# A change to a kernel

A Trainium2 kernel in Tile for eight cores. Each change is traced through the code before it is run; then its result is given, and at the end why.

## The inputs

From the reference program:

~~~python
kernel_name = 'mk_adj_preln_d2_adj_r2_860890'
~~~

The reference program's inputs, by name, type and shape, before any split over the cores:

~~~text
x: bfloat16 [2048, 256]
adj: bfloat16 [2048, 2048]
L0_gnn_W: bfloat16 [256, 256]
L0_gnn_attn_l: bfloat16 [256, 1]
L0_gnn_attn_r: bfloat16 [256, 1]
L1_gnn_W1: bfloat16 [256, 64]
L1_gnn_W2: bfloat16 [64, 64]
L1_gnn_W3: bfloat16 [256, 64]
L1_gnn_U1: bfloat16 [2, 256, 256]
L1_gnn_U2: bfloat16 [2, 256, 256]
L1_gnn_U3: bfloat16 [2, 256, 256]
L1_gnn_gamma: bfloat16 [256]
L1_gnn_beta: bfloat16 [256]
~~~

## The kernel

This version passes the check below.

~~~python
import math
import numpy as np
import concourse.bass as bass
from concourse import mybir
from concourse.masks import make_identity
AF = mybir.ActivationFunctionType
OP = mybir.AluOpType
AX = mybir.AxisListType
ET = mybir.EngineType
bf = mybir.dt.bfloat16
f32 = mybir.dt.float32
N_BIS = 8
RANGE = math.log(20480.0)
W = 258
def input_shard_spec():
    eight = ("core_a", "core_b", "hbm")
    return {"x": (eight, None), "adj": (eight, None)}
def kernel(tc, ins, outs):
    nc = tc.nc
    V, S, G, T = nc.vector, nc.scalar, nc.gpsimd, nc.tensor
    S.preload_act_table_set("natural_log_exp_and_others")
    with (
        tc.sbuf_pool(name="p", bufs=1) as p,
        tc.sbuf_pool(name="w2", bufs=2) as w2,
        tc.psum_pool(name="pa", bufs=2) as pa,
    ):
        def mk(shape, dt, name):
            return p.tile(shape, dt, name=name)
        pbs = []
        def bigpool(on):
            if on:
                cm = tc.psum_pool(name="pb", bufs=3)
                pbs.append((cm, cm.__enter__()))
            else:
                pbs.pop()[0].__exit__(None, None, None)
        def big(shape, dt=f32):
            return pbs[-1][1].tile(shape, dt, name="big")
        bigpool(True)
        def sm(shape, dt=f32):
            return pa.tile(shape, dt, name="sm")
        as_, aall = mk([128, 4], f32, "as_"), mk([128, 8, 4], f32, "aall")
        hs, hall = mk([128, 2, W], bf, "hs"), mk([128, 8, 2, W], bf, "hall")
        xs, xall = mk([128, 2, W], bf, "xs"), mk([128, 8, 2, W], bf, "xall")
        xas, xaall = mk([128, 2, W], bf, "xas"), mk([128, 8, 2, W], bf, "xaall")
        ks = [mk([64, 256], bf, "ks%d" % s) for s in range(2)]
        kall = [mk([65, 8, 256], bf, "kall%d" % s) for s in range(2)]
        fbs, fball = mk([128, 2, 512], bf, "fbs"), mk([128, 8, 2, 512], bf, "fball")
        css, csall = mk([128, 16], f32, "css"), mk([128, 16], f32, "csall")
        os_, oall = mk([128, 2, 256], bf, "os_"), mk([128, 8, 2, 256], bf, "oall")
        shared = [t[:] for t in (aall, hall, xall, xaall, fball, csall)] + [k[0:64] for k in kall]
        with (
            tc.manual_schedule(engines={ET.PE, ET.DVE, ET.Activation, ET.Pool}),
            tc.collective(replica_groups=[list(range(8))], shared_outs=shared, sems=8) as cc,
        ):
            sems = list(cc.sems)
            def gather(dst, src):
                waits.append(send(dst, src))
                wait()
            waits = []
            def wait():
                cc.wait_inc(*waits[0][:2], acquire=[waits[0][2]])
                waits.pop(0)
            def send(dst, src):
                sem = sems.pop(0)
                d = dst.rearrange("p r a b -> p r (a b)") if len(dst.shape) == 4 else dst
                s = src.rearrange("p a b -> p (a b)") if len(src.shape) == 3 else src
                n = cc.remote_dma_broadcast_einops(d, s, remote_sem=sem, repeat="R p f -> S p R f")
                return sem, n, dst
            x = mk([128, 2, 256], bf, "x")
            adj = mk([128, 2, 2048], bf, "adj")
            Ws = mk([128, 2, 256], bf, "Ws")
            alr = mk([128, 2, 2], bf, "alr")
            W1, W3 = mk([128, 2, 64], bf, "W1"), mk([128, 2, 64], bf, "W3")
            Wm2 = mk([64, 64], bf, "Wm2")
            gam, bet = mk([128, 256], bf, "gam"), mk([128, 256], bf, "bet")
            U = [mk([128, 2, 2, 256], bf, "U%d" % k) for k in range(3)]
            ld = nc.sync.dma_start
            ld(out=x[:], in_=ins["x"].rearrange("(t p) d -> p t d", p=128))
            ld(out=Ws[:], in_=ins["L0_gnn_W"].rearrange("(b p) o -> p b o", p=128))
            for k, nm in enumerate(("L0_gnn_attn_l", "L0_gnn_attn_r")):
                ld(out=alr[:, :, k:k + 1], in_=ins[nm].rearrange("(b p) o -> p b o", p=128))
            for t in range(2):
                ld(out=adj[:, t, :], in_=ins["adj"][t * 128:(t + 1) * 128, :])
            ld(out=W1[:], in_=ins["L1_gnn_W1"].rearrange("(b p) o -> p b o", p=128))
            ld(out=Wm2[:], in_=ins["L1_gnn_W2"][:, :])
            ld(out=W3[:], in_=ins["L1_gnn_W3"].rearrange("(b p) o -> p b o", p=128))
            for k in range(3):
                ld(out=U[k][:], in_=ins["L1_gnn_U%d" % (k + 1)].rearrange("s (b p) o -> p s b o", p=128))
            ld(out=gam[:], in_=ins["L1_gnn_gamma"][:].partition_broadcast(128))
            ld(out=bet[:], in_=ins["L1_gnn_beta"][:].partition_broadcast(128))
            TT = range(2)
            idf = mk([128, 128], f32, "idf")
            idb = mk([128, 128], bf, "idb")
            idh = mk([128, N_BIS, 128], bf, "idh")
            make_identity(nc, idf[:])
            V.tensor_copy(idb[:], idf[:])
            one = mk([128, 1], bf, "one")
            neg = mk([128, 1], bf, "neg")
            sg = mk([128, 4], bf, "sg")
            kq_ = [mk([128, 4], f32, "kq%d" % k) for k in TT]
            eps = mk([128, 1], f32, "eps")
            mid = mk([128, 1], f32, "mid")
            G.memset(eps[:], 1e-5)
            G.memset(mid[:], -0.5 * RANGE)
            G.memset(one[:], 1.0)
            G.memset(neg[:], -1.0)
            for b in (sg, *kq_, as_):
                G.memset(b[:], 0.0)
            for b in (hs, xs, xas):
                G.memset(b[:, :, 256:258], 1.0)
            xm1 = mk([128, 2, 256], f32, "xm1")
            G.tensor_scalar(xm1[:], x[:], 1.0, None, OP.subtract)
            G.memset(kall[0][64:65], 1.0)
            def warm(k, small=False):
                if k:
                    ps = sm([128, 512]) if small else big([128, 512])
                    for _ in range(k):
                        T.matmul(ps[:], lhsT=idb[:], rhs=adj[:, 0, 0:512], start=True, stop=True)
            fill = []
            def slot(k):
                for _ in range(k):
                    if fill:
                        fill.pop(0)()
            def flush():
                slot(len(fill))
            WARM = (5, 12, 4, 4, 4, 0)
            mv0 = mk([128, 2, 2], f32, "mv0")
            st0 = mk([128, 2, 6], f32, "st0")
            tmp0 = mk([128, 2, 256], f32, "tmp0")
            h0 = mk([128, 2, 256], bf, "h0")
            rs0 = mk([128, 2], f32, "rs0")
            WT = mk([128, 2, 256], bf, "WT")
            Wa = mk([128, 2, 2], bf, "Wa")
            h0T = mk([128, 2, 256], bf, "h0T")
            V.bn_stats(st0[:, 0, :], x[:, 0, :])
            V.bn_stats(st0[:, 1, :], x[:, 1, :])
            V.bn_aggr(mv0[:, 0, :], st0[:, 0, :])
            V.bn_aggr(mv0[:, 1, :], st0[:, 1, :])
            S.activation(rs0[:], mv0[:, :, 1], AF.Ln, bias=eps[:])
            S.activation(rs0[:], rs0[:], AF.Exp, scale=-0.5)
            psw = sm([128, 2, 2, 128], bf)
            for t in range(2):
                for b in range(2):
                    T.transpose(psw[:, b, t, :], Ws[:, t, b * 128:(b + 1) * 128], idb[:])
            S.activation(WT[:], psw[:].rearrange("p b t i -> p b (t i)"), AF.Copy)
            for t in range(2):
                V.tensor_scalar(tmp0[:, t, :], x[:, t, :], mv0[:, t, 0:1], 0.0, OP.subtract, OP.max)
            pw = sm([128, 2, 2])
            for b in range(2):
                for o in range(2):
                    T.matmul(pw[:, b, :], lhsT=WT[:, o, b * 128:(b + 1) * 128], rhs=alr[:, o, :], start=o == 0, stop=o == 1)
            S.activation(Wa[:], pw[:], AF.Copy)
            ph0 = sm([128, 2, 2, 128], bf)
            for t in range(2):
                V.tensor_scalar(h0[:, t, :], tmp0[:, t, :], rs0[:, t:t + 1], None, OP.mult)
                for b in range(2):
                    T.transpose(ph0[:, b, t, :], h0[:, t, b * 128:(b + 1) * 128], idb[:])
            V.tensor_copy(h0T[:], ph0[:].rearrange("p b t i -> p b (t i)"))
            pab = big([128, 2, 512])
            pa2 = sm([128, 2])
            ph = big([128, 2, 512])
            for b in range(2):
                T.matmul(pab[:, 1, 0:256], lhsT=Wa[:, b, 1:2].to_broadcast([128, 128]), rhs=h0T[:, b, :], start=b == 0, stop=b == 1)
            for t in range(2):
                for b in range(2):
                    T.matmul(pa2[:, t:t + 1], lhsT=h0T[:, b, t * 128:(t + 1) * 128], rhs=Wa[:, b, 1:2], start=b == 0, stop=b == 1)
            V.tensor_reduce(as_[:, 2:3], pab[:, 1, 0:256], AX.X, OP.max)
            V.tensor_copy(as_[:, 0:2], pa2[:])
            waits.append(send(aall[:], as_[:]))
            for t in range(2):
                for b in range(2):
                    T.matmul(ph[:, t, 0:256], lhsT=h0T[:, b, t * 128:(t + 1) * 128], rhs=Ws[:, b, :], start=b == 0, stop=b == 1)
            V.tensor_copy(hs[:, 0, 0:256], ph[:, 0, 0:256])
            S.activation(hs[:, 1, 0:256], ph[:, 1, 0:256], AF.Copy)
            waits.append(send(hall[:], hs[:]))
            wait()
            wait()
            for b in range(2):
                T.matmul(pab[:, 0, 0:256], lhsT=Wa[:, b, 0:1].to_broadcast([128, 128]), rhs=h0T[:, b, :], start=b == 0, stop=b == 1)
            a1b = mk([128, 256], f32, "a1b")
            S.activation(a1b[:], pab[:, 0, 0:256], AF.Copy)
            adjT = mk([128, 16, 256], bf, "adjT")
            psT = [None, None]
            def adjtr(g, t):
                if t == 0:
                    psT[g] = big([128, 8, 256], bf)
                for k in range(8):
                    j = 8 * g + k
                    T.transpose(psT[g][:, k, t * 128:(t + 1) * 128], adj[:, t, j * 128:(j + 1) * 128], idb[:])
            adjtr(0, 0)
            adjtr(0, 1)
            def adjev(q, eng):
                src = psT[q // 2][:, 4 * (q % 2):4 * (q % 2) + 4, :]
                if eng is V:
                    V.tensor_copy(adjT[:, 4 * q:4 * q + 4, :], src)
                else:
                    S.activation(adjT[:, 4 * q:4 * q + 4, :], src, AF.Copy)
            adjev(0, S)
            a2x = mk([128, 1], f32, "a2x")
            bj = mk([128, 8, 2], f32, "bj")
            sp = mk([128, 256], f32, "sp")
            rj, F2 = mk([128, 16], f32, "rj"), mk([128, 16], f32, "F2")
            E2 = mk([128, 256], bf, "E2")
            V.tensor_reduce(a2x[:], aall[:, :, 2], AX.X, OP.max)
            V.tensor_scalar(sp[:], a1b[:], a2x[:], 0.0, OP.add, OP.max)
            V.tensor_scalar(bj[:], aall[:, :, 0:2], a2x[:], None, OP.subtract)
            S.activation(E2[:], sp[:], AF.Exp, scale=-0.8)
            bjf = bj[:].rearrange("p a b -> p (a b)")
            S.activation(rj[:], bjf, AF.Exp, scale=0.8)
            S.activation(F2[:], bjf, AF.Exp, scale=0.2)
            adjev(1, S)
            W1T = mk([64, 2, 128], bf, "W1T")
            W12 = mk([128, 2, 64], bf, "W12")
            psq = sm([64, 2, 128], bf)
            for b in range(2):
                T.transpose(psq[:, b, :], W1[:, b, :], idb[:])
            S.activation(W1T[:], psq[:], AF.Copy)
            adjtr(1, 0)
            adjtr(1, 1)
            pwq = sm([128, 2, 64])
            for b in range(2):
                T.matmul(pwq[:, b, :], lhsT=W1T[:, b, :], rhs=Wm2[:], start=True, stop=True)
            pcs = sm([128, 16])
            for j in range(16):
                for t in range(2):
                    T.matmul(pcs[:, j:j + 1], lhsT=adj[:, t, j * 128:(j + 1) * 128], rhs=one[:], start=t == 0, stop=t == 1)
            adjev(2, S)
            adjev(3, S)
            S.activation(W12[:], pwq[:], AF.Copy)
            S.activation(css[:], pcs[:], AF.Copy)
            warm(WARM[0])
            mu = [mk([128, 16, 2, 66], bf, "mu%d" % t) for t in TT]
            sem = sems.pop(0)
            n = cc.remote_dma_broadcast_einops(csall[:], css[:], remote_sem=sem, rearrange="R p (S f) -> S p (R f)")
            cc.wait_inc(sem, n, acquire=[csall[:]])
            for n in range(N_BIS):
                G.tensor_scalar(idh[:, n, :], idf[:], 2.0 ** -(n + 2), None, OP.mult)
            for b in mu:
                G.memset(b[:, :, :, 64:66], 1.0)
            G.memset(kall[1][64:65], 1.0)
            po = [sm([128, 257]) for t in range(2)]
            t4 = mk([128, 16, 256], bf, "t4")
            t1 = [None] * 4
            def l0a(g):
                t1[g] = w2.tile([128, 4, 256], bf, name="t1")
                for k in range(4):
                    j = 4 * g + k
                    V.tensor_scalar(t1[g][:, k, :], E2[:], rj[:, j:j + 1], F2[:, j:j + 1], OP.max, OP.mult)
            def l0b(g):
                V.tensor_tensor(t4[:, 4 * g:4 * g + 4, :], t1[g][:], adjT[:, 4 * g:4 * g + 4, :], OP.mult)
            l0a(0)
            for g in range(4):
                if g < 3:
                    l0a(g + 1)
                l0b(g)
                js = range(4 * g, 4 * g + 4)
                for j, t in [(j, t) for j in js for t in TT] if g < 3 else [(j, t) for t in TT for j in js]:
                    T.matmul(po[t][:], lhsT=t4[:, j, t * 128:(t + 1) * 128], rhs=hall[:, j // 2, j % 2, 0:257], start=j == 0, stop=j == 15)
            warm(WARM[1])
            x1 = mk([128, 2, 256], f32, "x1")
            rd = mk([128, 2], f32, "rd")
            mv1 = mk([128, 2, 2], f32, "mv1")
            st1 = mk([128, 2, 6], f32, "st1")
            rs1 = mk([128, 2], f32, "rs1")
            xT = mk([128, 2, 256], bf, "xT")
            ez = mk([128, 2, 256], f32, "ez")
            rl = mk([128, 2, 256], f32, "rl")
            qT = [mk([65, 256], bf, "qT%d" % s) for s in range(2)]
            for t in TT:
                V.tensor_scalar(rd[:, t:t + 1], po[t][:, 256:257], 1e-9, None, OP.add)
            V.reciprocal(rd[:], rd[:])
            for t in TT:
                S.activation(ez[:, t, :], po[t][:, 0:256], AF.Exp, scale=rd[:, t:t + 1])
            V.scalar_tensor_tensor(rl[:, 1, :], po[1][:, 0:256], rd[:, 1:2], xm1[:, 1, :], OP.mult, OP.add)
            S.activation(rl[:, 0, :], po[0][:, 0:256], AF.Relu, scale=rd[:, 0:1])
            V.scalar_tensor_tensor(ez[:, 0, :], ez[:, 0, :], 1.0, xm1[:, 0, :], OP.min, OP.add)
            V.tensor_tensor(rl[:, 1, :], rl[:, 1, :], xm1[:, 1, :], OP.max)
            V.tensor_tensor(x1[:, 0, :], ez[:, 0, :], rl[:, 0, :], OP.add)
            V.bn_stats(st1[:, 0, :], x1[:, 0, :])
            V.scalar_tensor_tensor(x1[:, 1, :], ez[:, 1, :], 1.0, rl[:, 1, :], OP.min, OP.add)
            V.bn_aggr(mv1[:, 0, :], st1[:, 0, :])
            V.bn_stats(st1[:, 1, :], x1[:, 1, :])
            V.bn_aggr(mv1[:, 1, :], st1[:, 1, :])
            for t in TT:
                S.activation(rs1[:, t:t + 1], mv1[:, t, 1:2], AF.Ln, bias=eps[:])
                S.activation(rs1[:, t:t + 1], rs1[:, t:t + 1], AF.Exp, scale=-0.5)
            for t in TT:
                V.tensor_scalar(ez[:, t, :], x1[:, t, :], mv1[:, t, 0:1], 0.0, OP.subtract, OP.max)
                V.tensor_scalar(xs[:, t, 0:256], ez[:, t, :], rs1[:, t:t + 1], None, OP.mult)
            def xtr(src, dst, t):
                ps = sm([128, 2, 128], bf)
                for b in range(2):
                    T.transpose(ps[:, b, :], src[:, t, b * 128:(b + 1) * 128], idb[:])
                if t:
                    V.tensor_copy(dst[:, :, t * 128:(t + 1) * 128], ps[:])
                else:
                    S.activation(dst[:, :, t * 128:(t + 1) * 128], ps[:], AF.Copy)
            def kproj(s, xt, t, pk):
                for b in range(2):
                    T.matmul(pk[:, t, 0:128], lhsT=W3[:, b, :], rhs=xt[:, b, t * 128:(t + 1) * 128], start=b == 0, stop=b == 1)
                if t:
                    V.tensor_copy(ks[s][:, 128:256], pk[:, 1, 0:128])
                else:
                    S.activation(ks[s][:, 0:128], pk[:, 0, 0:128], AF.Copy)
            def qproj(s, xt):
                pq = big([64, 256])
                for b in range(2):
                    T.matmul(pq[:], lhsT=W12[:, b, :], rhs=xt[:, b, :], start=b == 0, stop=b == 1)
                S.activation(qT[s][0:64], pq[:], AF.Copy)
            pk = big([64, 2, 512])
            xtr(xs, xT, 0)
            xtr(xs, xT, 1)
            kproj(0, xT, 0, pk)
            kproj(0, xT, 1, pk)
            qproj(0, xT)
            warm(WARM[2])
            waits.append(send(kall[0][0:64], ks[0][:]))
            waits.append(send(xall[:], xs[:]))
            wait()
            wait()
            x1b = mk([128, 2, 256], f32, "x1b")
            G.tensor_tensor(x1b[:], x1[:], bet[:, None, :].to_broadcast([128, 2, 256]), OP.add)
            eT = mk([128, 2, 16, 128], bf, "eT")
            def attend(s, xx, early, finish):
                nm = "a%d" % s
                q = qT[s]
                kf = kall[s][:].rearrange("p r i -> p (r i)")
                nmx = mk([128, 2], bf, nm + "nmx")
                mx = mk([128, 2, 2], f32, nm + "mx")
                nc9 = mk([128, 2], f32, nm + "nc9")
                F = mk([128, 4], f32, nm + "F")
                def row(t, c):
                    ps = big([128, 1024])
                    for h in range(2):
                        T.matmul(ps[:, h * 512:(h + 1) * 512], lhsT=q[0:64, t * 128:(t + 1) * 128], rhs=kf[0:64, c * 1024 + h * 512:c * 1024 + (h + 1) * 512], start=True, stop=True)
                    return ps
                lg = mk([128, 2, 1024], bf, "lg")
                def fold(o):
                    w, a, b = 1024, lg[:, 0, :], lg[:, 1, :]
                    while True:
                        V.tensor_tensor(lg[:, 1, 0:w], a, b, OP.max)
                        if w == 128:
                            break
                        w //= 2
                        a, b = lg[:, 1, 0:w], lg[:, 1, w:2 * w]
                    V.tensor_reduce(o, lg[:, 1, 0:w], AX.X, OP.max)
                def ev(c, ps):
                    S.activation(lg[:, c, :], ps[:], AF.Copy)
                def negmax(t):
                    if t:
                        V.tensor_scalar(nmx[:, 1:2], mx[:, 1, 0:1], -1.0, None, OP.mult)
                    else:
                        V.tensor_scalar(nmx[:, 0:1], mx[:, 0, 0:1], mx[:, 0, 1:2], -1.0, OP.max, OP.mult)
                def bcmax(t):
                    ps = sm([128, 128])
                    T.matmul(ps[:], lhsT=nmx[:, t:t + 1].to_broadcast([128, 128]), rhs=idb[:], start=True, stop=True)
                    return ps
                def expT(t, c):
                    ps = big([128, 8, 128])
                    for k in range(8):
                        j = 8 * c + k
                        T.matmul(ps[:, k, :], lhsT=kf[0:65, j * 128:(j + 1) * 128], rhs=q[0:65, t * 128:(t + 1) * 128], start=True, stop=True)
                    S.activation(eT[:, t, 8 * c:8 * c + 8, :], ps[:], AF.Exp)
                ps00, ps01, ps10 = row(0, 0), row(0, 1), row(1, 0)
                V.tensor_reduce(mx[:, 0, 0:1], ps00[:], AX.X, OP.max)
                ev(0, ps10)
                ps11 = row(1, 1)
                V.tensor_reduce(mx[:, 0, 1:2], ps01[:], AX.X, OP.max)
                negmax(0)
                ev(1, ps11)
                warm(WARM[3 + s], True)
                slot(FILL0[0])
                pn = bcmax(0)
                S.activation(q[64:65, 0:128], pn[64:65, :], AF.Copy)
                expT(0, 0)
                expT(0, 1)
                fold(mx[:, 1, 0:1])
                negmax(1)
                slot(FILL0[1])
                pn = bcmax(1)
                slot(FILL0[2])
                def uni(t, c):
                    V.tensor_scalar(mu[t][:, 8 * c:8 * c + 8, :, 0:64], eT[:, t, 8 * c:8 * c + 8, :].rearrange("p j (h i) -> p j h i", h=2), math.exp(-0.5 * RANGE), None, OP.is_ge)
                def sl(h):
                    return slice(64 * h, 64 * h + 64)
                def fmm(t, h, m, w):
                    for j in range(16):
                        T.matmul(dg[2 * t + h][:, 0:w], lhsT=eT[:, t, j, :], rhs=m[:, j, 0:w], start=j == 0, stop=j == 15)
                def uf(t):
                    for h in TT:
                        fmm(t, h, mu[t][:, :, h, :], 65)
                        if h == 0:
                            S.activation(nc9[:, t:t + 1], dg[2 * t][:, 64:65], AF.Copy, scale=-0.9)
                V.tensor_copy(q[64:65, 128:256], pn[64:65, :])
                uni(0, 0)
                uni(0, 1)
                expT(1, 0)
                expT(1, 1)
                bigpool(False)
                pf = tc.psum_pool(name="pf", bufs=1)
                pfp = pf.__enter__()
                f2, f3, k0, k1, f0, f1 = [pfp.tile([128, 512], f32, name="f%d" % k) for k in range(6)]
                dg = [f0, f1, f2, f3]
                kb = [k0, k1]
                uf(0)
                tbs = [None] * 4
                tbf = [None] * 2
                pend = []
                def upd(i, n):
                    t, h = i // 2, i % 2
                    junk = w2.tile([128, 64], f32, name="junk")
                    V.tensor_tensor_reduce(junk[sl(h)], dg[i][sl(h), 0:64], idf[sl(h), sl(h)], 1.0, 0.0, OP.mult, OP.add, F[sl(h), i:i + 1])
                    ident = idh[:, n - 1, sl(h)]
                    o = kb[h][:, t * 64:t * 64 + 64]
                    if n > 1:
                        lk = kq_[(n - 1) % 2][:, i:i + 1].bitcast(bf)[:, 1:2]
                        T.matmul(o, lhsT=lk.to_broadcast([128, 128]), rhs=idb[:, sl(h)], start=True, stop=False)
                    if n == N_BIS:
                        T.matmul(o, lhsT=neg[:].to_broadcast([128, 128]), rhs=ident, start=False, stop=False)
                    S.activation(sg[sl(h), i:i + 1], F[sl(h), i:i + 1], AF.Sign, bias=nc9[sl(h), t:t + 1])
                    drain()
                    T.matmul(o, lhsT=sg[:, i:i + 1].to_broadcast([128, 128]), rhs=ident, start=n == 1, stop=True)
                    if n < N_BIS:
                        tbs[i] = w2.tile([128, 64], bf, name="tb%d" % i)
                        d = tbs[i][:]
                    else:
                        if h == 0:
                            tbf[t] = w2.tile([128, 128], bf, name="tbf%d" % t)
                        d = tbf[t][:, sl(h)]
                    def tail():
                        S.activation(d, o, AF.Exp, scale=RANGE, bias=mid[:])
                        if n < N_BIS:
                            k = kq_[n % 2]
                            S.activation(k[sl(h), i:i + 1], sg[sl(h), i:i + 1], AF.Identity, scale=2.0 ** -(n + 1), bias=kq_[1 - n % 2][sl(h), i:i + 1] if n > 1 else 0.0)
                    pend.append(tail)
                def drain():
                    while pend:
                        pend.pop(0)()
                def mask(i, n):
                    t, h = i // 2, i % 2
                    m = w2.tile([128, 16, 64], bf, name="m%d" % i)
                    V.tensor_tensor(m[:], eT[:, t, :, sl(h)], tbs[i][:, None, :].to_broadcast([128, 16, 64]), OP.is_ge)
                    fmm(t, h, m, 64)
                uni(1, 0)
                upd(0, 1)
                upd(1, 1)
                drain()
                uni(1, 1)
                uf(1)
                for n in range(2, N_BIS + 1):
                    mask(0, n)
                    if n == 2:
                        upd(2, 1)
                    upd(3, n - 1)
                    slot(FILL(n, 0))
                    mask(1, n)
                    upd(0, n)
                    slot(FILL(n, 1))
                    mask(2, n)
                    upd(1, n)
                    slot(FILL(n, 2))
                    mask(3, n)
                    upd(2, n)
                    slot(FILL(n, 3))
                flush()
                ap = [None, None]
                fm = [w2.tile([128, 16, 128], bf, name="mf%d" % t) for t in TT]
                me = [w2.tile([128, 16, 128], bf, name="me%d" % t) for t in TT]
                def fmask(t, c):
                    j = slice(8 * c, 8 * c + 8)
                    V.tensor_tensor(fm[t][:, j, :], eT[:, t, j, :], tbf[t][:, None, :].to_broadcast([128, 8, 128]), OP.is_ge)
                def fmul(t, c):
                    j = slice(8 * c, 8 * c + 8)
                    V.tensor_tensor(me[t][:, j, :], fm[t][:, j, :], eT[:, t, j, :], OP.mult)
                    if c == 0:
                        ap[t] = sm([128, 257])
                    for j in range(8 * c, 8 * c + 8):
                        T.matmul(ap[t][:], lhsT=me[t][:, j, :], rhs=xx[:, j // 2, j % 2, 0:257], start=j == 0, stop=j == 15)
                fmask(0, 0)
                upd(3, N_BIS)
                drain()
                fmul(0, 0)
                fmask(0, 1)
                fmul(0, 1)
                fmask(1, 0)
                fmul(1, 0)
                early(ap)
                fmask(1, 1)
                fmul(1, 1)
                pf.__exit__(None, None, None)
                bigpool(True)
                finish(ap)
            rc = mk([128, 2, 2], f32, "rc")
            ZA = mk([128, 2, 256], f32, "ZA")
            fb2 = mk([128, 2, 512], bf, "fb2")
            fbT = [mk([128, 4, 256], bf, "fbT%d" % s) for s in range(2)]
            cs = mk([128, 2], f32, "cs")
            st = {}
            def smoothing(s, src_all, own, width):
                def colsum():
                    V.tensor_reduce(cs[:], csall[:].rearrange("p (r f) -> p f r", r=8), AX.X, OP.add)
                if s == 0:
                    fill.append(colsum)
                for t in range(2):
                    def mm(j, t=t):
                        if j == 0:
                            st["ps"] = sm([128, width])
                        if j < 16:
                            T.matmul(st["ps"][:], lhsT=adjT[:, j, t * 128:(t + 1) * 128], rhs=src_all[:, j // 2, j % 2, 0:width], start=j == 0, stop=False)
                        else:
                            T.matmul(st["ps"][:], lhsT=idb[:], rhs=own[:, t, 0:width], start=False, stop=True)
                    for j in range(17):
                        fill.append(lambda j=j, mm=mm: mm(j))
                    def evac(t=t):
                        ps = st["ps"]
                        if s == 0:
                            V.tensor_scalar(rc[:, t, 0:1], ps[:, 256:257], 1e-12, None, OP.max)
                            V.tensor_scalar(rc[:, t, 1:2], cs[:, t:t + 1], 1.0, 1e-12, OP.add, OP.max)
                            V.reciprocal(rc[:, t, :], rc[:, t, :])
                    if s == 0:
                        fill.append(evac)
                    for k in range(2):
                        def sc(t=t, k=k):
                            ps = st["ps"]
                            o = fbs if s == 0 else fb2
                            S.activation(o[:, t, k * 256:(k + 1) * 256], ps[:, k * 256:(k + 1) * 256] if s else ps[:, 0:256], AF.Copy, scale=rc[:, t, k:k + 1])
                        fill.append(sc)
                if s == 0:
                    fill.append(lambda: waits.append(send(fball[:], fbs[:])))
            def zpart(s, base):
                o = fbs if s == 0 else fb2
                for t in range(2):
                    def tr(t=t):
                        ps = sm([128, 4, 128], bf)
                        for b in range(4):
                            T.transpose(ps[:, b, :], o[:, t, b * 128:(b + 1) * 128], idb[:])
                        S.activation(fbT[s][:, :, t * 128:(t + 1) * 128], ps[:], AF.Copy)
                    fill.append(tr)
                    def zz(t=t):
                        ps = sm([128, 256])
                        for k in range(4):
                            T.matmul(ps[:], lhsT=fbT[s][:, k, t * 128:(t + 1) * 128], rhs=U[k // 2][:, s, k % 2, :], start=k == 0, stop=k == 3)
                        V.tensor_tensor(ZA[:, t, :], ps[:], base[:, t, 0:256], OP.add)
                    fill.append(zz)
            rr = mk([128, 2], f32, "rr")
            xaT = mk([128, 2, 256], bf, "xaT")
            def early0(ap):
                V.reciprocal(rr[:, 0:1], ap[0][:, 256:257])
                S.activation(xas[:, 0, 0:256], ap[0][:, 0:256], AF.Copy, scale=rr[:, 0:1])
            def finish0(ap):
                xtr(xas, xaT, 0)
                pk = big([64, 2, 512])
                kproj(1, xaT, 0, pk)
                V.reciprocal(rr[:, 1:2], ap[1][:, 256:257])
                S.activation(xas[:, 1, 0:128], ap[1][:, 0:128], AF.Copy, scale=rr[:, 1:2])
                V.tensor_scalar(xas[:, 1, 128:256], ap[1][:, 128:256], rr[:, 1:2], None, OP.mult)
                xtr(xas, xaT, 1)
                kproj(1, xaT, 1, pk)
                qproj(1, xaT)
            FILL, FILL0 = lambda n, k: 2 if n < 4 else 1, (0, 4, 3)
            smoothing(0, xall, xs, 257)
            zpart(0, xs)
            attend(0, xall, early0, finish0)
            waits.insert(1, send(kall[1][0:64], ks[1][:]))
            wait()
            wait()
            zx = []
            for t in TT:
                pz = big([128, 2, 512])
                for k in (1, 0):
                    for b in range(2):
                        T.matmul(pz[:, k, 0:256], lhsT=xaT[:, b, t * 128:(t + 1) * 128], rhs=U[2][:, k, b, :], start=b == 0, stop=b == 1)
                S.activation(xas[:, t, 0:256], pz[:, 1, 0:256], AF.Copy)
                zx.append(pz)
            waits.append(send(xaall[:], xas[:]))
            wait()
            for t in TT:
                V.tensor_tensor(ZA[:, t, :], zx[t][:, 0, 0:256], ZA[:, t, :], OP.add)
            smoothing(1, fball, fbs, 512)
            zpart(1, ZA)
            slot(4)
            FILL, FILL0 = lambda n, k: k % 2 if n < 6 else 1, (4, 3, 2)
            mv = mk([128, 2, 2], f32, "mv2")
            stt = mk([128, 2, 6], f32, "st2")
            rs = mk([128, 2], f32, "rs2")
            nm2 = mk([128, 1], f32, "nm2")
            def finish1(ap):
                for t in TT:
                    V.reciprocal(rr[:, t:t + 1], ap[t][:, 256:257])
                    V.scalar_tensor_tensor(ZA[:, t, :], ap[t][:, 0:256], rr[:, t:t + 1], ZA[:, t, :], OP.mult, OP.add)
                    V.bn_stats(stt[:, t, :], ZA[:, t, :])
                    V.bn_aggr(mv[:, t, :], stt[:, t, :])
                    S.activation(rs[:, t:t + 1], mv[:, t, 1:2], AF.Ln, bias=eps[:])
                    S.activation(rs[:, t:t + 1], rs[:, t:t + 1], AF.Exp, scale=-0.5)
                    if t == 0:
                        V.tensor_scalar(nm2[:], mv[:, 0, 0:1], rs[:, 0:1], -1.0, OP.mult, OP.mult)
                        S.activation(ez[:, 0, :], ZA[:, 0, :], AF.Identity, scale=rs[:, 0:1], bias=nm2[:])
                        G.tensor_tensor(ez[:, 0, :], ez[:, 0, :], gam[:], OP.mult)
                        G.tensor_tensor(os_[:, 0, :], ez[:, 0, :], x1b[:, 0, :], OP.add)
                V.tensor_scalar(ez[:, 1, :], ZA[:, 1, :], mv[:, 1, 0:1], rs[:, 1:2], OP.subtract, OP.mult)
                V.tensor_tensor(ez[:, 1, :], ez[:, 1, :], gam[:], OP.mult)
                V.tensor_tensor(os_[:, 1, :], ez[:, 1, :], x1b[:, 1, :], OP.add)
            attend(1, xaall, lambda ap: None, finish1)
            bigpool(False)
        with tc.collective(replica_groups=[list(range(8))], shared_outs=[oall[:, :, 0], oall[:, :, 1]], sems=2, stream="out") as cc:
            for t in range(2):
                n = cc.remote_dma_broadcast_einops(oall[:, :, t], os_[:, t], remote_sem=cc.sems[t], repeat="R p f -> S p R f")
                cc.wait_inc(cc.sems[t], n, acquire=[oall[:, :, t]])
        ov = outs[0].rearrange("(r t p) d -> p r t d", p=128, t=2)
        for t, eng in enumerate((nc.sync, nc.scalar)):
            eng.dma_start(out=ov[:, :, t], in_=oall[:, :, t])
~~~

## The check

Each version is built for the chip and then run in the instruction-level simulator with its race detector on. The run must end, and the outputs must be finite and agree with the reference within bounds. A version can fail by a data race, a semaphore race, a deadlock, NaN or inf, wrong values, a read of memory that it has not written, or a refusal by the build. The simulator fills memory that was never written with NaN and refuses most reads of bytes that still belong to an earlier tile. Tile gives a tile its slot at its first write; tiles of one tag take their slots in the order in which the code first writes them, while other ready work may be reordered; a deadlock over slots is found when the kernel is built. The race detector takes semaphore waits and drains, with what follows from them, as order. Queue order serves between TensorE's matmuls and transposes, except in the row-tile case below; on another engine it does not order a compute instruction's write after an earlier compute instruction's read, whatever the distance. It also counts as data races, when nothing orders them, two engines on one PSUM bank and 32-partition quadrant, reads included; two matmuls from different row tiles of one tiling mode into one bank and quadrant; and two Pool instructions in which different Q7 cores both read or both write the same 16 partitions, the cores being counted from each operand's start partition. A wait on an engine's compute instruction covers its earlier compute instructions. Most reads of SBUF or PSUM bytes last written under another tensor's name are refused, padding included.

## Change 1, to the kernel above

~~~diff
--- before.py
+++ after.py
@@ -43,7 +43,7 @@
         xs, xall = mk([128, 2, W], bf, "xs"), mk([128, 8, 2, W], bf, "xall")
         xas, xaall = mk([128, 2, W], bf, "xas"), mk([128, 8, 2, W], bf, "xaall")
         ks = [mk([64, 256], bf, "ks%d" % s) for s in range(2)]
-        kall = [mk([65, 8, 256], bf, "kall%d" % s) for s in range(2)]
+        kall = [mk([128, 8, 256], bf, "kall%d" % s) for s in range(2)]
         fbs, fball = mk([128, 2, 512], bf, "fbs"), mk([128, 8, 2, 512], bf, "fball")
         css, csall = mk([128, 16], f32, "css"), mk([128, 16], f32, "csall")
         os_, oall = mk([128, 2, 256], bf, "os_"), mk([128, 8, 2, 256], bf, "oall")
@@ -89,6 +89,8 @@
             ld(out=gam[:], in_=ins["L1_gnn_gamma"][:].partition_broadcast(128))
             ld(out=bet[:], in_=ins["L1_gnn_beta"][:].partition_broadcast(128))
             TT = range(2)
+            dum = mk([128, 512], bf, "dum")
+            V.memset(dum[:], 0.0)
             idf = mk([128, 128], f32, "idf")
             idb = mk([128, 128], bf, "idb")
             idh = mk([128, N_BIS, 128], bf, "idh")
@@ -108,14 +110,18 @@
                 G.memset(b[:], 0.0)
             for b in (hs, xs, xas):
                 G.memset(b[:, :, 256:258], 1.0)
+            qT = [mk([128, 256], bf, "qT%d" % s) for s in range(2)]
             xm1 = mk([128, 2, 256], f32, "xm1")
             G.tensor_scalar(xm1[:], x[:], 1.0, None, OP.subtract)
+            G.memset(kall[0][64:128], 0.0)
             G.memset(kall[0][64:65], 1.0)
+            for q in qT:
+                G.memset(q[64:128], 0.0)
             def warm(k, small=False):
                 if k:
                     ps = sm([128, 512]) if small else big([128, 512])
                     for _ in range(k):
-                        T.matmul(ps[:], lhsT=idb[:], rhs=adj[:, 0, 0:512], start=True, stop=True)
+                        T.matmul(ps[:], lhsT=dum[:, 0:128], rhs=dum[:], start=True, stop=True)
             fill = []
             def slot(k):
                 for _ in range(k):
@@ -123,7 +129,8 @@
                         fill.pop(0)()
             def flush():
                 slot(len(fill))
-            WARM = (5, 12, 4, 4, 4, 0)
+            WARM = (5, 19, 6, 6, 0, 0, 5, 3)
+            warm(WARM[6])
             mv0 = mk([128, 2, 2], f32, "mv0")
             st0 = mk([128, 2, 6], f32, "st0")
             tmp0 = mk([128, 2, 256], f32, "tmp0")
@@ -142,6 +149,7 @@
             for t in range(2):
                 for b in range(2):
                     T.transpose(psw[:, b, t, :], Ws[:, t, b * 128:(b + 1) * 128], idb[:])
+            warm(WARM[7])
             S.activation(WT[:], psw[:].rearrange("p b t i -> p b (t i)"), AF.Copy)
             for t in range(2):
                 V.tensor_scalar(tmp0[:, t, :], x[:, t, :], mv0[:, t, 0:1], 0.0, OP.subtract, OP.max)
@@ -173,7 +181,6 @@
             V.tensor_copy(hs[:, 0, 0:256], ph[:, 0, 0:256])
             S.activation(hs[:, 1, 0:256], ph[:, 1, 0:256], AF.Copy)
             waits.append(send(hall[:], hs[:]))
-            wait()
             wait()
             for b in range(2):
                 T.matmul(pab[:, 0, 0:256], lhsT=Wa[:, b, 0:1].to_broadcast([128, 128]), rhs=h0T[:, b, :], start=b == 0, stop=b == 1)
@@ -208,6 +215,10 @@
             bjf = bj[:].rearrange("p a b -> p (a b)")
             S.activation(rj[:], bjf, AF.Exp, scale=0.8)
             S.activation(F2[:], bjf, AF.Exp, scale=0.2)
+            t13 = mk([128, 4, 256], bf, "t13")
+            for j in (14, 15):
+                G.tensor_scalar(t13[:, j - 12, :], E2[:], rj[:, j:j + 1], F2[:, j:j + 1], OP.max, OP.mult)
+            wait()
             adjev(1, S)
             W1T = mk([64, 2, 128], bf, "W1T")
             W12 = mk([128, 2, 64], bf, "W12")
@@ -237,24 +248,34 @@
                 G.tensor_scalar(idh[:, n, :], idf[:], 2.0 ** -(n + 2), None, OP.mult)
             for b in mu:
                 G.memset(b[:, :, :, 64:66], 1.0)
+            G.memset(kall[1][64:128], 0.0)
             G.memset(kall[1][64:65], 1.0)
             po = [sm([128, 257]) for t in range(2)]
             t4 = mk([128, 16, 256], bf, "t4")
             t1 = [None] * 4
             def l0a(g):
-                t1[g] = w2.tile([128, 4, 256], bf, name="t1")
-                for k in range(4):
+                if g == 3:
+                    t1[g] = t13
+                else:
+                    t1[g] = w2.tile([128, 4, 256], bf, name="t1")
+                for k in range(4 if g < 3 else 2):
                     j = 4 * g + k
                     V.tensor_scalar(t1[g][:, k, :], E2[:], rj[:, j:j + 1], F2[:, j:j + 1], OP.max, OP.mult)
-            def l0b(g):
-                V.tensor_tensor(t4[:, 4 * g:4 * g + 4, :], t1[g][:], adjT[:, 4 * g:4 * g + 4, :], OP.mult)
+            def l0b(g, a, b):
+                V.tensor_tensor(t4[:, 4 * g + a:4 * g + b, :], t1[g][:, a:b, :], adjT[:, 4 * g + a:4 * g + b, :], OP.mult)
             l0a(0)
             for g in range(4):
                 if g < 3:
                     l0a(g + 1)
-                l0b(g)
                 js = range(4 * g, 4 * g + 4)
-                for j, t in [(j, t) for j in js for t in TT] if g < 3 else [(j, t) for t in TT for j in js]:
+                if g < 3:
+                    l0b(g, 0, 4)
+                    order = [(j, t) for j in js for t in TT]
+                else:
+                    l0b(g, 0, 2)
+                    l0b(g, 2, 4)
+                    order = [(j, t) for t in TT for j in js]
+                for j, t in order:
                     T.matmul(po[t][:], lhsT=t4[:, j, t * 128:(t + 1) * 128], rhs=hall[:, j // 2, j % 2, 0:257], start=j == 0, stop=j == 15)
             warm(WARM[1])
             x1 = mk([128, 2, 256], f32, "x1")
@@ -265,7 +286,6 @@
             xT = mk([128, 2, 256], bf, "xT")
             ez = mk([128, 2, 256], f32, "ez")
             rl = mk([128, 2, 256], f32, "rl")
-            qT = [mk([65, 256], bf, "qT%d" % s) for s in range(2)]
             for t in TT:
                 V.tensor_scalar(rd[:, t:t + 1], po[t][:, 256:257], 1e-9, None, OP.add)
             V.reciprocal(rd[:], rd[:])
@@ -288,7 +308,7 @@
                 V.tensor_scalar(ez[:, t, :], x1[:, t, :], mv1[:, t, 0:1], 0.0, OP.subtract, OP.max)
                 V.tensor_scalar(xs[:, t, 0:256], ez[:, t, :], rs1[:, t:t + 1], None, OP.mult)
             def xtr(src, dst, t):
-                ps = sm([128, 2, 128], bf)
+                ps = big([128, 2, 128], bf)
                 for b in range(2):
                     T.transpose(ps[:, b, :], src[:, t, b * 128:(b + 1) * 128], idb[:])
                 if t:
@@ -332,7 +352,7 @@
                 def row(t, c):
                     ps = big([128, 1024])
                     for h in range(2):
-                        T.matmul(ps[:, h * 512:(h + 1) * 512], lhsT=q[0:64, t * 128:(t + 1) * 128], rhs=kf[0:64, c * 1024 + h * 512:c * 1024 + (h + 1) * 512], start=True, stop=True)
+                        T.matmul(ps[:, h * 512:(h + 1) * 512], lhsT=q[:, t * 128:(t + 1) * 128], rhs=kf[:, c * 1024 + h * 512:c * 1024 + (h + 1) * 512], start=True, stop=True)
                     return ps
                 lg = mk([128, 2, 1024], bf, "lg")
                 def fold(o):
@@ -359,7 +379,7 @@
                     ps = big([128, 8, 128])
                     for k in range(8):
                         j = 8 * c + k
-                        T.matmul(ps[:, k, :], lhsT=kf[0:65, j * 128:(j + 1) * 128], rhs=q[0:65, t * 128:(t + 1) * 128], start=True, stop=True)
+                        T.matmul(ps[:, k, :], lhsT=kf[:, j * 128:(j + 1) * 128], rhs=q[:, t * 128:(t + 1) * 128], start=True, stop=True)
                     S.activation(eT[:, t, 8 * c:8 * c + 8, :], ps[:], AF.Exp)
                 ps00, ps01, ps10 = row(0, 0), row(0, 1), row(1, 0)
                 V.tensor_reduce(mx[:, 0, 0:1], ps00[:], AX.X, OP.max)
@@ -403,6 +423,7 @@
                 dg = [f0, f1, f2, f3]
                 kb = [k0, k1]
                 uf(0)
+                slot(FILL0[3])
                 tbs = [None] * 4
                 tbf = [None] * 2
                 pend = []
@@ -462,7 +483,8 @@
                     mask(3, n)
                     upd(2, n)
                     slot(FILL(n, 3))
-                flush()
+                while st.get("open") or (s and fill):
+                    slot(1)
                 ap = [None, None]
                 fm = [w2.tile([128, 16, 128], bf, name="mf%d" % t) for t in TT]
                 me = [w2.tile([128, 16, 128], bf, name="me%d" % t) for t in TT]
@@ -479,6 +501,8 @@
                 fmask(0, 0)
                 upd(3, N_BIS)
                 drain()
+                pf.__exit__(None, None, None)
+                bigpool(True)
                 fmul(0, 0)
                 fmask(0, 1)
                 fmul(0, 1)
@@ -487,8 +511,6 @@
                 early(ap)
                 fmask(1, 1)
                 fmul(1, 1)
-                pf.__exit__(None, None, None)
-                bigpool(True)
                 finish(ap)
             rc = mk([128, 2, 2], f32, "rc")
             ZA = mk([128, 2, 256], f32, "ZA")
@@ -505,6 +527,7 @@
                     def mm(j, t=t):
                         if j == 0:
                             st["ps"] = sm([128, width])
+                            st["open"] = True
                         if j < 16:
                             T.matmul(st["ps"][:], lhsT=adjT[:, j, t * 128:(t + 1) * 128], rhs=src_all[:, j // 2, j % 2, 0:width], start=j == 0, stop=False)
                         else:
@@ -522,12 +545,13 @@
                     for k in range(2):
                         def sc(t=t, k=k):
                             ps = st["ps"]
+                            st["open"] = k == 0
                             o = fbs if s == 0 else fb2
                             S.activation(o[:, t, k * 256:(k + 1) * 256], ps[:, k * 256:(k + 1) * 256] if s else ps[:, 0:256], AF.Copy, scale=rc[:, t, k:k + 1])
                         fill.append(sc)
                 if s == 0:
                     fill.append(lambda: waits.append(send(fball[:], fbs[:])))
-            def zpart(s, base):
+            def fbtr(s):
                 o = fbs if s == 0 else fb2
                 for t in range(2):
                     def tr(t=t):
@@ -536,50 +560,63 @@
                             T.transpose(ps[:, b, :], o[:, t, b * 128:(b + 1) * 128], idb[:])
                         S.activation(fbT[s][:, :, t * 128:(t + 1) * 128], ps[:], AF.Copy)
                     fill.append(tr)
-                    def zz(t=t):
-                        ps = sm([128, 256])
-                        for k in range(4):
-                            T.matmul(ps[:], lhsT=fbT[s][:, k, t * 128:(t + 1) * 128], rhs=U[k // 2][:, s, k % 2, :], start=k == 0, stop=k == 3)
-                        V.tensor_tensor(ZA[:, t, :], ps[:], base[:, t, 0:256], OP.add)
-                    fill.append(zz)
+            def vstep(t):
+                ps = sm([128, 256])
+                for b in range(2):
+                    T.matmul(ps[:], lhsT=xaT[:, b, t * 128:(t + 1) * 128], rhs=U[2][:, 1, b, :], start=b == 0, stop=b == 1)
+                S.activation(xas[:, t, 0:256], ps[:], AF.Copy)
+            def zall(t):
+                c = slice(t * 128, (t + 1) * 128)
+                ops = [(idb[:], xs[:, t, 0:256])]
+                ops += [(xaT[:, b, c], U[2][:, 0, b, :]) for b in range(2)]
+                ops += [(fbT[s][:, k, c], U[k // 2][:, s, k % 2, :]) for s in range(2) for k in range(4)]
+                def part(a, b):
+                    if a == 0:
+                        st["ps"] = sm([128, 256])
+                        st["open"] = True
+                    for k in range(a, b):
+                        T.matmul(st["ps"][:], lhsT=ops[k][0], rhs=ops[k][1], start=k == 0, stop=k == 10)
+                    if b == 11:
+                        S.activation(ZA[:, t, :], st["ps"][:], AF.Copy)
+                        st["open"] = False
+                for a, b in ((0, 2), (2, 4), (4, 6), (6, 8), (8, 11)):
+                    fill.append(lambda a=a, b=b: part(a, b))
             rr = mk([128, 2], f32, "rr")
             xaT = mk([128, 2, 256], bf, "xaT")
+            pk1 = [None]
             def early0(ap):
                 V.reciprocal(rr[:, 0:1], ap[0][:, 256:257])
                 S.activation(xas[:, 0, 0:256], ap[0][:, 0:256], AF.Copy, scale=rr[:, 0:1])
+                xtr(xas, xaT, 0)
+                pk1[0] = big([64, 2, 512])
+                kproj(1, xaT, 0, pk1[0])
             def finish0(ap):
-                xtr(xas, xaT, 0)
-                pk = big([64, 2, 512])
-                kproj(1, xaT, 0, pk)
                 V.reciprocal(rr[:, 1:2], ap[1][:, 256:257])
                 S.activation(xas[:, 1, 0:128], ap[1][:, 0:128], AF.Copy, scale=rr[:, 1:2])
                 V.tensor_scalar(xas[:, 1, 128:256], ap[1][:, 128:256], rr[:, 1:2], None, OP.mult)
                 xtr(xas, xaT, 1)
-                kproj(1, xaT, 1, pk)
+                kproj(1, xaT, 1, pk1[0])
                 qproj(1, xaT)
-            FILL, FILL0 = lambda n, k: 2 if n < 4 else 1, (0, 4, 3)
+            FILL, FILL0 = lambda n, k: 1, (0, 3, 3, 4)
             smoothing(0, xall, xs, 257)
-            zpart(0, xs)
             attend(0, xall, early0, finish0)
-            waits.insert(1, send(kall[1][0:64], ks[1][:]))
+            while len(waits) < 1:
+                slot(1)
+            waits.append(send(kall[1][0:64], ks[1][:]))
+            for t in TT:
+                fill.insert(t, lambda t=t: vstep(t))
+            fill.insert(2, lambda: waits.append(send(xaall[:], xas[:])))
+            slot(3)
             wait()
             wait()
-            zx = []
+            wait()
+            fbtr(0)
+            smoothing(1, fball, fbs, 512)
+            fbtr(1)
             for t in TT:
-                pz = big([128, 2, 512])
-                for k in (1, 0):
-                    for b in range(2):
-                        T.matmul(pz[:, k, 0:256], lhsT=xaT[:, b, t * 128:(t + 1) * 128], rhs=U[2][:, k, b, :], start=b == 0, stop=b == 1)
-                S.activation(xas[:, t, 0:256], pz[:, 1, 0:256], AF.Copy)
-                zx.append(pz)
-            waits.append(send(xaall[:], xas[:]))
-            wait()
-            for t in TT:
-                V.tensor_tensor(ZA[:, t, :], zx[t][:, 0, 0:256], ZA[:, t, :], OP.add)
-            smoothing(1, fball, fbs, 512)
-            zpart(1, ZA)
-            slot(4)
-            FILL, FILL0 = lambda n, k: k % 2 if n < 6 else 1, (4, 3, 2)
+                zall(t)
+            slot(7)
+            FILL, FILL0 = lambda n, k: 1, (4, 4, 4, 3)
             mv = mk([128, 2, 2], f32, "mv2")
             stt = mk([128, 2, 6], f32, "st2")
             rs = mk([128, 2], f32, "rs2")
@@ -593,7 +630,7 @@
                     S.activation(rs[:, t:t + 1], mv[:, t, 1:2], AF.Ln, bias=eps[:])
                     S.activation(rs[:, t:t + 1], rs[:, t:t + 1], AF.Exp, scale=-0.5)
                     if t == 0:
-                        V.tensor_scalar(nm2[:], mv[:, 0, 0:1], rs[:, 0:1], -1.0, OP.mult, OP.mult)
+                        G.tensor_scalar(nm2[:], mv[:, 0, 0:1], rs[:, 0:1], -1.0, OP.mult, OP.mult)
                         S.activation(ez[:, 0, :], ZA[:, 0, :], AF.Identity, scale=rs[:, 0:1], bias=nm2[:])
                         G.tensor_tensor(ez[:, 0, :], ez[:, 0, :], gam[:], OP.mult)
                         G.tensor_tensor(os_[:, 0, :], ez[:, 0, :], x1b[:, 0, :], OP.add)
~~~

### Trace

1. Hunks in order.
- `kall` grows from 65 to 128 partitions, with the same bytes per partition.
- `dum` [128,512] bf is added and zeroed by V. `qT` moves up and becomes [128,256], with Pool memsets of `[64:128]` on `kall` and `qT`. `warm` multiplies `dum`. `WARM` has eight entries and there are two new calls.
- One `wait()` moves below the Pool writes into the new `t13`. `l0a`/`l0b` split group 3.
- `xtr` goes from tag `sm` to tag `big`. `row` and `expT` contract over 128 partitions.
- `slot(FILL0[3])` is new, and `flush()` becomes a loop on `st["open"]`. The `pf` exit moves above `fmul(0, 0)`.
- `zpart` becomes `fbtr`, `vstep` and `zall`. The order of sends and waits after `attend(0)` changes, and `nm2` moves to Pool.

2. Are all 128 rows of the wider contraction written? `kall[0]` rows 64-127 get 0.0, then row 64 gets 1.0. `kall[1]` gets the same after the csall wait. Rows 0-63 come from the remote broadcast. `qT` rows 64-127 are zeroed by `G.memset(q[64:128], 0.0)`, and rows 0-63 come from `qproj`. No NaN reaches the array.

3. Does row 64 disturb `row`? Its product is q[64]·1. All four `row` calls precede `S.activation(q[64:65, 0:128], pn[64:65, :], AF.Copy)` and the V copy of columns 128:256, so q[64] is 0 there. Each `s` has its own `qT`. In `expT`, row 64 supplies −max as before, and rows 65-127 add 0·0.

4. Do the nested Pool memsets involve different cores? Both start at partition 64, so core 0 takes 64-79 in both. Counted from the start partition, the same core writes row 64 twice. The two tile accesses overlap, so Tile tracks the pair in any case.

5. Is `t13` complete? Pool writes j=14 and 15 at indices 2 and 3. `l0a(3)` runs `range(2)` and writes 0 and 1, with j=12 and 13. `l0b(3, 0, 2)` covers t4 12-13 and `l0b(3, 2, 4)` covers 14-15. The operands E2, rj, F2 and `t13` are all SBUF, which Pool may read and write. E2, rj and F2 are written just before. Each `t13` element has one writer.

6. Are the early waits paired? After two sends `waits` is [aall, hall]. The first `wait()` takes aall, which `a2x` needs. The moved one takes hall before the `po` matmuls. The csall wait is separate, so the list is empty afterwards. Sems used are aall, hall, csall, kall0, xall, fball, kall1 and xaall, which is eight of eight.

7. Count `fill` for s=0: colsum, 2×(17 mm + evac + 2 sc) and one send make 42. Slots: 0+3+3+4=10, then n=2..8 with four each gives 28, total 38. Item 38 is the second t's mm(16), so `open` is True. The loop pops evac, sc(0) with open True, and sc(1) with open False, then stops. Only the send remains. `while len(waits) < 1` pops it, giving [fball], then kall1 is appended. Two `vstep`s and the xaall send are inserted and `slot(3)` runs them. Three waits match three sends, and `fbs` was complete before its send.

8. Count `fill` for s=1: 2 tr + 38 + 2 tr + 10 parts = 52. Slots 7+15+28=50, and `(s and fill)` drains the last two. `zall` has 1+2+8=11 operands, and the parts end at 11 with stop at k==10. ZA is thus written for both t before `finish1` reads it.

9. Can the two `sm` slots lock? For s=0, the FILL0 pops between pn1 and its copy are mm2-4. For s=1, `slot(7)` gives two tr and mm0-4, FILL0[0] gives mm5-8, FILL0[1] gives mm9-12 and FILL0[2] gives mm13-16. None allocates while `pn` is held. The open accumulator holds one slot, and pn0 is read before pn1 takes the other. At `fmul`, `open` is False, so `ap[0]` and `ap[1]` take both slots. `early0` would then stall on `sm`, but `xtr` now asks for `big`.

10. `big` after the earlier exit: xtr #1, pk1 #2 held, xtr #3, qproj #4 onto the released #1. Three buffers of two banks plus two `sm` banks make eight. Before `pf.__exit__`, `upd(3, N_BIS)` and `drain()` have issued every reader of f0-f3, k0 and k1. No later line touches them, so the banks change hands with their accesses recorded.

11. Are values preserved? The old ZA was xs + fbT·U + xaT·U[2][:,0], and `zall` sums the same terms, xs through identity. `vstep` uses U[2][:,1] as pz[:,1] did, and it writes xas only in columns 0:256, so the ones at 256:258 survive. It comes after the transposes that read xas. `nm2` on Pool has SBUF operands and one pointer scalar.

12. Space. Growth is `dum` 1024 plus `t13` 2048. Pool `w2`: t1 4096, junk 512, tb 1024, tbf 1024, m 16384, mf 16384, me 16384, giving 55808. Pool `p`, each tile rounded to 32 B: collective buffers 65088; loads 18080; dum 1024; identities 2816; constants 224; qT 1024; xm1 2048; first-layer tiles 5280; a1b and adjT 9216; exp tiles 1760; t13 2048; W1T and W12 768; mu 8448; t4 8192; x1 to rl 7328; x1b and eT 10240; attend scalars and lg 4352; rc to xaT 9312; final statistics 160. That gives 157408, and 213216 in all.

13. The Trainium skill's SBUF page gives about 208 KiB usable, or 212992. Rounded, the sum is 224 over. Rounding accounts for 788 of it, and unrounded the sum is 212428, which is 564 under. The page's figure is approximate, and the printed lines do not show the allocator's exact limit or rounding. The suspicion stays open.

14. Other neighbours. `warm` writes `big` or `sm` tiles that nobody reads, and `dum` is set by V before its first matmul. The added matmuls sit on TensorE in their own banks.

15. Weighing. No ordering, slot count, wait or value was found wrong. The one open matter is SBUF space, which a build would refuse first if the limit is strict. The riskiest new access is the 128-row read of `kall` and `qT`, closed by `G.memset(kall[1][64:128], 0.0)` and the matching memsets. The forecast is a pass, with a refusal for space as the alternative.

Verdict before the run: it passes the check (chance of passing: 68 in 100).

### Result

The version was refused by the build.

~~~text
ValueError: Not enough space for pool "w2" with 54.5 kb per partition, max_allocated=0 in MemoryType.SB. There was 54.125 kb per partition left
Pool allocated at kernel.py:29
~~~

## Trying a fix

Step 13 left this fault open: the message's 54.5 kb is step 12's 55808 bytes for "w2", and only 54.125 kb, or 55424 bytes, is left. Change 1's `t13` and `dum` create the 384-byte gap; the dead-before-`lg` tile `t13` can share that slot.

~~~diff
--- before.py
+++ after.py
@@ -216,5 +216,5 @@
             S.activation(rj[:], bjf, AF.Exp, scale=0.8)
             S.activation(F2[:], bjf, AF.Exp, scale=0.2)
-            t13 = mk([128, 4, 256], bf, "t13")
+            t13 = mk([128, 4, 256], bf, "lg")
             for j in (14, 15):
                 G.tensor_scalar(t13[:, j - 12, :], E2[:], rj[:, j:j + 1], F2[:, j:j + 1], OP.max, OP.mult)
~~~

`t13` takes 2048 bytes of the 4096-byte `lg` slot, so 57472 bytes should be left for the 55808 of "w2". The last read of `t13` is in `l0b(3, 2, 4)`, before the first `ev` writes `lg`, and both halves of `lg` are written before `fold` reads them. No slot cycle follows. The main risk is a second fault in the untested fill, PSUM or Pool changes that the refusal hid. Chance of passing: 77 in 100.

The patched version passed the check.

The patched version passed in the simulator and was not run on a chip. The patch cures the shortage, as `t13` no longer takes 2048 bytes of its own. It gives up no part of the change and no overlap, because `lg` is first written from products that already depend on the reads of `t13`. Sharing the slot of `eT`, also first written in `attend`, would do as well. No hunk of change 1 was tested alone.

## Why change 1 failed

The build decides by its own count of the SBUF that is left, and the Trainium skill's SBUF page gives about 208 KiB usable, which agrees approximately. Before the change the kernel had 2688 bytes per partition to spare, and the change adds 3072. The tags of `w2` did not change. Raising `kall` and `qT` to 128 partitions costs nothing per partition.

On a chip. The build refuses this version, so no program exists and nothing reaches a chip.

The trace in hindsight. Step 13 went wrong. Step 12's sum holds on recount and was already 224 above 212992. Step 13 then set it aside with "unrounded the sum is 212428" and treated rounding as unknown. Tile pads every SBUF tile to 32 bytes per partition, so the rounded figure was the one to use, and it pointed to a refusal. Step 9 also errs, without effect on the forecast, where it says that `early0` would stall on `sm`: the last read of `ap[0]` there is the activation that writes `xas[:, 0, 0:256]`, and `xtr` has to wait for that activation in any case, so the slot of `ap[0]` would be free for it.

The message puts the usable space at 212832 if that count of `p` is complete, 160 bytes under the page's approximate figure; nothing printed accounts for the 160. A second check was available: the diff adds 3072 bytes to `p` and frees none in either pool, so a passing kernel near the limit could not be assumed to have room. Step 15 called the space "The one open matter" yet forecast a pass. The pass of the patched version, which differs from the failing one in the slot of `t13` alone, shows that space was the one fault that the check had to find.

To carry over. When a change adds tiles to a kernel within a few KiB of the SBUF limit, total all SBUF pools that are open at the same time, with the 32-byte padding and each tag times its `bufs`, and let a padded sum above the limit decide the forecast.
